# A change to a kernel

A Trainium2 kernel in Tile for eight cores. Each change is traced through the code before it is run; then its result is given, and at the end why.

## The inputs

From the reference program:

~~~python
kernel_name = 'mk_macaron_d2_jaxref_r8_f5cf4f'
~~~

The reference program's inputs, by name, type and shape, before any split over the cores:

~~~text
L0_attn_x: bfloat16 [16, 256, 128]
L0_attn_Wqa: bfloat16 [128, 64]
L0_attn_Wqb: bfloat16 [64, 128]
L0_attn_Wkva: bfloat16 [128, 32]
L0_attn_Wkvb: bfloat16 [32, 64]
L0_attn_Wout: bfloat16 [128, 128]
L0_attn_bout: bfloat16 [128]
L0_ffn_w_gate: bfloat16 [352, 128]
L0_ffn_w_up: bfloat16 [352, 128]
L0_ffn_w_down: bfloat16 [128, 352]
L1_attn_Wqkv: bfloat16 [128, 384]
L1_attn_bqkv: bfloat16 [384]
L1_attn_Wout: bfloat16 [128, 128]
L1_attn_bout: bfloat16 [128]
L1_ffn_router_w: bfloat16 [8, 128]
L1_ffn_w_gate: bfloat16 [8, 128, 512]
L1_ffn_w_up: bfloat16 [8, 128, 512]
L1_ffn_w_down: bfloat16 [8, 512, 128]
~~~

## The kernel

This version passes the check below.

~~~python
import numpy as np
from concourse import mybir
import concourse.bass as bass
F32 = mybir.dt.float32
F32R = mybir.dt.float32r
F16 = mybir.dt.float16
BF16 = mybir.dt.bfloat16
I16 = mybir.dt.int16
OP = mybir.AluOpType
ACT = mybir.ActivationFunctionType
AX = mybir.AxisListType
def input_shard_spec():
    return {"L0_attn_x": (("core_a", "core_b", "hbm"), None, None)}
def _host_consts():
    d = 8
    inv_freq = (1.0 / 10000.0 ** (np.arange(0, d, 2, dtype=np.float32) / d)).astype(np.float32)
    t = np.arange(256, dtype=np.float32)
    fr = np.outer(t, inv_freq).astype(np.float32)
    cos, sin = np.cos(fr), np.sin(fr)
    tab = np.zeros((128, 2, 16), np.float32)
    for tt in range(2):
        c, s = cos[tt * 128:(tt + 1) * 128], sin[tt * 128:(tt + 1) * 128]
        tab[:, tt, 0:8:2] = c
        tab[:, tt, 1:8:2] = c
        tab[:, tt, 8:16:2] = -s
        tab[:, tt, 9:16:2] = s
    return tab.reshape(128, 32)
def kernel(tc, ins, outs):
    nc = tc.nc
    import ml_dtypes
    V, S, G, T = nc.vector, nc.scalar, nc.gpsimd, nc.tensor
    ident_d = nc.inline_tensor(np.eye(128, dtype=np.float32).astype(ml_dtypes.bfloat16), name="ident_c")
    identf_d = nc.inline_tensor(np.eye(128, dtype=np.float32), name="identf_c")
    identh_d = nc.inline_tensor(np.eye(128, dtype=np.float16), name="identh_c")
    rope_d = nc.inline_tensor(_host_consts(), name="rope_c")
    sel = np.zeros((8, 8, 128), np.float32)
    for e in range(8):
        sel[e, e, :] = 1.0
    sel_d = nc.inline_tensor(sel.reshape(8, 1024).astype(ml_dtypes.bfloat16), name="sel_c")
    kk, qq = np.meshgrid(np.arange(128), np.arange(128), indexing="xy")
    NEG = -30000.0
    msk = np.zeros((128, 2, 128), np.float32)
    msk[:, 0, :] = np.where(kk > qq, NEG, 0.0)
    msk[:, 1, :] = np.where(kk < qq, NEG, 0.0)
    msk_d = nc.inline_tensor(msk.reshape(128, 256), name="mask_c")
    import contextlib
    st = contextlib.ExitStack()
    with st:
        cp = st.enter_context(tc.sbuf_pool(name="const", bufs=1))
        wk = st.enter_context(tc.sbuf_pool(name="work", bufs=1))
        ps = st.enter_context(tc.psum_pool(name="psum", bufs=2))
        def sb(shape, dt, name):
            return cp.tile(shape, dt, name=name)
        x_bf = sb([128, 4, 128], BF16, "x_bf")
        nc.sync.dma_start(out=x_bf[:], in_=ins["L0_attn_x"].rearrange("b (t p) e -> p (b t) e", p=128))
        wgu_n = sb([88, 8, 128], BF16, "wgu_n")
        nc.scalar.dma_start(out=wgu_n[:, 0:4, :], in_=ins["L0_ffn_w_gate"].rearrange("(c p) h -> p c h", p=88))
        nc.scalar.dma_start(out=wgu_n[:, 4:8, :], in_=ins["L0_ffn_w_up"].rearrange("(c p) h -> p c h", p=88))
        wd_n = sb([128, 352], BF16, "wd_n")
        nc.sync.dma_start(out=wd_n[:], in_=ins["L0_ffn_w_down"][:, :])
        ident = sb([128, 128], BF16, "ident")
        nc.sync.dma_start(out=ident[:], in_=ident_d[:, :])
        identh = sb([128, 128], F16, "identh")
        nc.sync.dma_start(out=identh[:], in_=identh_d[:, :])
        identf = sb([128, 128], F32, "identf")
        nc.sync.dma_start(out=identf[:], in_=identf_d[:, :])
        rope = sb([128, 2, 16], F32, "rope")
        nc.sync.dma_start(out=rope[:], in_=rope_d[:, :].rearrange("p (t c) -> p t c", t=2))
        wqa = sb([128, 64], BF16, "wqa")
        nc.sync.dma_start(out=wqa[:], in_=ins["L0_attn_Wqa"][:, :])
        wqb = sb([64, 128], BF16, "wqb")
        nc.sync.dma_start(out=wqb[:], in_=ins["L0_attn_Wqb"][:, :])
        wkva = sb([128, 32], BF16, "wkva")
        nc.sync.dma_start(out=wkva[:], in_=ins["L0_attn_Wkva"][:, :])
        wkvb = sb([32, 64], BF16, "wkvb")
        nc.sync.dma_start(out=wkvb[:], in_=ins["L0_attn_Wkvb"][:, :])
        wo0 = sb([128, 128], BF16, "wo0")
        nc.sync.dma_start(out=wo0[:], in_=ins["L0_attn_Wout"][:, :])
        bo0 = sb([1, 128], BF16, "bo0")
        nc.sync.dma_start(out=bo0[:], in_=ins["L0_attn_bout"][None, :])
        wqkv1 = sb([128, 384], BF16, "wqkv1")
        nc.sync.dma_start(out=wqkv1[:], in_=ins["L1_attn_Wqkv"][:, :])
        bq1 = sb([1, 384], BF16, "bq1")
        nc.sync.dma_start(out=bq1[:], in_=ins["L1_attn_bqkv"][None, :])
        wo1 = sb([128, 128], BF16, "wo1")
        nc.sync.dma_start(out=wo1[:], in_=ins["L1_attn_Wout"][:, :])
        bo1 = sb([1, 128], BF16, "bo1")
        nc.sync.dma_start(out=bo1[:], in_=ins["L1_attn_bout"][None, :])
        rw = sb([8, 128], BF16, "rw")
        nc.sync.dma_start(out=rw[:], in_=ins["L1_ffn_router_w"][:, :])
        selt = sb([8, 8, 128], BF16, "selt")
        nc.sync.dma_start(out=selt[:], in_=sel_d[:, :].rearrange("k (e m) -> k e m", e=8))
        maskt = sb([128, 2, 128], F32, "maskt")
        nc.sync.dma_start(out=maskt[:], in_=msk_d[:, :].rearrange("p (t c) -> p t c", t=2))
        mwg = sb([128, 8, 512], BF16, "mwg")
        mwu = sb([128, 8, 512], BF16, "mwu")
        mwd = sb([128, 8, 4, 128], BF16, "mwd")
        for h in range(2):
            es = slice(4 * h, 4 * h + 4)
            nc.sync.dma_start(out=mwg[:, es, :], in_=ins["L1_ffn_w_gate"][es].rearrange("e k f -> k e f"))
            nc.sync.dma_start(out=mwu[:, es, :], in_=ins["L1_ffn_w_up"][es].rearrange("e k f -> k e f"))
            nc.sync.dma_start(out=mwd[:, es], in_=ins["L1_ffn_w_down"][es].rearrange("e (c p) d -> p e c d", p=128))
        ones = sb([128, 512], BF16, "ones")
        V.memset(ones[:], 1.0)
        nhalf = sb([128, 4], F32, "nhalf")
        V.memset(nhalf[:], -0.5)
        zrow = sb([1, 512], BF16, "zrow")
        V.memset(zrow[:], 0.0)
        def bc(ap, n):
            return ap.unsqueeze(len(ap.shape)).to_broadcast(list(ap.shape) + [n])
        def quant(src, dst, P, nb, tag, floor=1e-12, bufs=1):
            amax = wk.tile([128, nb], F32, name="q_amax", tag=tag + "a", bufs=bufs)[:P]
            V.tensor_reduce(out=amax, in_=src, axis=AX.X, op=OP.max, apply_absolute_value=True)
            V.tensor_scalar(out=amax, in0=amax, scalar1=1.0 / 6.0, scalar2=floor, op0=OP.mult, op1=OP.max)
            inv = wk.tile([128, nb], F32, name="q_inv", tag=tag + "i", bufs=bufs)[:P]
            V.tensor_scalar(out=inv, in0=amax, scalar1=1.0 + 2.0 ** -16, scalar2=None, op0=OP.mult)
            V.reciprocal(out=inv, in_=inv)
            xn = wk.tile([128, nb, 16], F32, name="q_xn", tag={"wq1": "P0", "wq2": "P1"}.get(tag, tag + "x"), bufs=bufs)[:P]
            V.tensor_tensor(out=xn, in0=src, in1=bc(inv, 16), op=OP.mult)
            m = wk.tile([128, nb, 16], BF16, name="q_m", tag=tag + "m", bufs=bufs)[:P]
            V.tensor_scalar(out=m.bitcast(I16), in0=xn.bitcast(I16)[:, :, 1::2], scalar1=0x7F80, scalar2=None, op0=OP.bitwise_and)
            V.tensor_scalar(out=m, in0=m, scalar1=1.0, scalar2=96.0, op0=OP.max, op1=OP.mult)
            t = wk.tile([128, nb, 16], BF16, name="q_t", tag=tag + "t", bufs=bufs)[:P]
            V.tensor_tensor(out=t, in0=xn, in1=m, op=OP.add)
            V.tensor_tensor(out=t, in0=t, in1=m, op=OP.subtract)
            V.tensor_tensor(out=dst, in0=t, in1=bc(amax, 16), op=OP.mult)
        wgu_q = sb([88, 8, 128], F32, "wgu_q")
        quant(wgu_n[:].rearrange("p c (b k) -> p (c b) k", k=16), wgu_q[:].rearrange("p c (b k) -> p (c b) k", k=16), 88, 64, "wq1", bufs=1)
        wd_q = sb([128, 352], BF16, "wd_q")
        quant(wd_n[:].rearrange("p (b k) -> p b k", k=16), wd_q[:].rearrange("p (b k) -> p b k", k=16), 128, 22, "wq2", bufs=1)
        wguT = sb([128, 2, 352], F32R, "wguT")
        for c in range(8):
            pt = ps.tile([128, 88], F32, name="pt", tag="big", bufs=3)
            T.transpose(pt[:], wgu_q[:, c, :], identf[:88, :88])
            S.copy(out=wguT[:, c // 4, (c % 4) * 88:(c % 4) * 88 + 88], in_=pt[:])
        wdT = sb([128, 3, 128], BF16, "wdT")
        CH = [(0, 128), (128, 128), (256, 96)]
        for c, (o, n) in enumerate(CH):
            pt = ps.tile([128, 128], BF16, name="pt", tag="big", bufs=3)
            T.transpose(pt[:n, :], wd_q[:, o:o + n], ident[:])
            S.copy(out=wdT[:n, c, :], in_=pt[:n, :])
        w0 = sb([128, 192], F32R, "w0")
        pt = ps.tile([128, 128], BF16, name="pt", tag="big", bufs=3)
        T.transpose(pt[:64, :], wqa[:], ident[:])
        wqaT = sb([64, 128], BF16, "wqaT")
        S.copy(out=wqaT[:], in_=pt[:64, :])
        pt = ps.tile([128, 128], BF16, name="pt", tag="big", bufs=3)
        T.transpose(pt[:32, :], wkva[:], ident[:])
        wkvaT = sb([32, 128], BF16, "wkvaT")
        S.copy(out=wkvaT[:], in_=pt[:32, :])
        pw = ps.tile([128, 512], F32, name="pw", tag="acc")
        T.matmul(pw[:, 0:128], wqaT[:], wqb[:], start=True, stop=True)
        S.copy(out=w0[:, 0:128], in_=pw[:, 0:128])
        pw = ps.tile([128, 512], F32, name="pw", tag="acc")
        T.matmul(pw[:, 0:64], wkvaT[:], wkvb[:], start=True, stop=True)
        S.copy(out=w0[:, 128:192].rearrange("p (c f) -> p f c", c=2), in_=pw[:, 0:64].rearrange("p (f c) -> p f c", c=2))
        wqk1 = sb([128, 2, 4, 4, 32], BF16, "wqk1")
        G.memset(wqk1[:], 0.0)
        bqk1 = sb([1, 2, 4, 4, 32], BF16, "bqk1")
        G.memset(bqk1[:], 0.0)
        for c in range(2):
            G.tensor_copy(out=wqk1[:, c, :, :, 0:8], in_=wqkv1[:, c * 128:(c + 1) * 128].rearrange("p (i j d) -> p i j d", i=4, j=4))
            G.tensor_copy(out=bqk1[:, c, :, :, 0:8], in_=bq1[:, c * 128:(c + 1) * 128].rearrange("p (i j d) -> p i j d", i=4, j=4))
        pb = ps.tile([128, 512], F32, name="pb", tag="acc")
        for c in range(2):
            for i in range(4):
                T.matmul(pb[:, c * 4 + i:c * 4 + i + 1], bqk1[:, c, i].rearrange("p j d -> p (j d)"), ones[0:1, 0:1], start=True, stop=True)
        bcol = sb([128, 8], F32, "bcol")
        V.tensor_copy(out=bcol[:], in_=pb[:, 0:8])
        pbv = ps.tile([128, 512], F32, name="pbv", tag="acc")
        T.matmul(pbv[:, 0:128], bq1[:, 256:384], ones[0:1, 0:128], start=True, stop=True)
        bvb = sb([128, 128], BF16, "bvb")
        V.tensor_copy(out=bvb[:], in_=pbv[:, 0:128])
        bout = sb([128, 2, 128], F32, "bout")
        pbo = ps.tile([128, 512], F32, name="pbo", tag="acc")
        T.matmul(pbo[:, 0:128], ones[0:1, 0:128], bo0[:], start=True, stop=True)
        V.tensor_copy(out=bout[:, 0, :], in_=pbo[:, 0:128])
        pbo = ps.tile([128, 512], F32, name="pbo", tag="acc")
        T.matmul(pbo[:, 0:128], ones[0:1, 0:128], bo1[:], start=True, stop=False)
        T.matmul(pbo[:, 0:128], bvb[:], wo1[:], start=False, stop=True)
        V.tensor_copy(out=bout[:, 1, :], in_=pbo[:, 0:128])
        pt = ps.tile([128, 128], BF16, name="pt", tag="big", bufs=3)
        T.transpose(pt[:, 0:8], rw[:], ident[:8, :8])
        rwT = sb([128, 8], BF16, "rwT")
        S.copy(out=rwT[:], in_=pt[:, 0:8])
        qpad = [sb([128, 2, 5, 4, 32], F16, f"qpad{b}") for b in range(2)]
        vaug0 = [sb([128, 2, 4, 9], F16, f"vaug0{b}") for b in range(2)]
        vaug1 = [sb([128, 2, 16, 9], F16, f"vaug1{b}") for b in range(2)]
        for b in range(2):
            G.memset(qpad[b][:], 0.0)
            G.memset(vaug0[b][:], 1.0)
            G.memset(vaug1[b][:], 1.0)
        lall = sb([128, 4, 32], F32, "lall")
        def wt(shape, dt, name, b, bufs=1):
            return wk.tile(shape, dt, name=name, tag=f"{name}{b}", bufs=bufs)
        def big(shape, dt, name):
            return ps.tile(shape, dt, name=name, tag="big", bufs=3)
        def acc(shape, dt, name):
            return ps.tile(shape, dt, name=name, tag="acc", bufs=2)
        def lnorm(xin, b, dt):
            stt = wt([128, 2, 6], F32, "ln_st", b)
            mv = wt([128, 2, 2], F32, "ln_mv", b)
            for i in range(2):
                V.bn_stats(out=stt[:, i, :], in_=xin[:, i, :])
            for i in range(2):
                V.bn_aggr(out=mv[:, i, :], in_=stt[:, i, :])
            rs = wt([128, 2], F32, "ln_rs", b)
            V.tensor_scalar(out=rs[:], in0=mv[:, :, 1], scalar1=1e-5, scalar2=None, op0=OP.add)
            G.tensor_tensor(out=rs[:], in0=rs[:], in1=nhalf[:, 0:2], op=OP.pow)
            xn = wt([128, 2, 128], dt, "ln_xn" + ("f" if dt == F32 else "b"), b)
            for i in range(2):
                V.tensor_scalar(out=xn[:, i, :], in0=xin[:, i, :], scalar1=mv[:, i, 0:1], scalar2=rs[:, i:i + 1], op0=OP.subtract, op1=OP.mult)
            return xn
        def transp(src, b, f32):
            pt = big([128, 256], F32 if f32 else BF16, "ptx")
            for i in range(2):
                T.transpose(pt[:, i * 128:(i + 1) * 128], src[:, i, :], identf[:] if f32 else ident[:])
            o = wt([128, 256], F32R if f32 else BF16, "xT" + ("f" if f32 else "b"), b)
            S.copy(out=o[:], in_=pt[:])
            return o
        def ffn(b, xin, xout):
            xn = lnorm(xin, b, F32)
            yield
            xq = wt([128, 2, 128], F32, "xq", b)
            quant(xn[:].rearrange("p n (b k) -> p (n b) k", k=16), xq[:].rearrange("p n (b k) -> p (n b) k", k=16), 128, 16, f"qx{b}")
            yield
            xqT = transp(xq, b, True)
            h = wt([128, 2, 352], F32, "ffn_h", b)
            for i in range(2):
                gu = big([128, 2, 512], F32, "gu")
                for c in range(2):
                    T.matmul(gu[:, c, 0:352], xqT[:, i * 128:(i + 1) * 128], wguT[:, c, :], start=True, stop=True)
                th = wt([128, 352], F32, "ffn_t", b, 2)
                S.activation(out=th[:], in_=gu[:, 0, 0:352], func=ACT.Tanh, scale=0.5)
                V.scalar_tensor_tensor(out=h[:, i, :], in0=th[:], scalar=1.0, in1=gu[:, 0, 0:352], op0=OP.add, op1=OP.mult)
                V.tensor_tensor(out=h[:, i, :], in0=h[:, i, :], in1=gu[:, 1, 0:352], op=OP.mult)
                yield
            hq = wt([128, 2, 352], BF16, "ffn_hq", b)
            hqT = wt([128, 2, 3, 128], BF16, "ffn_hqT", b)
            for i in range(2):
                quant(h[:, i].rearrange("p (b k) -> p b k", k=16), hq[:, i].rearrange("p (b k) -> p b k", k=16), 128, 22, f"qh{b}{i}", floor=2e-12)
                pt = big([128, 512], BF16, "pth")
                for c, (o, n) in enumerate(CH):
                    T.transpose(pt[:n, c * 128:(c + 1) * 128], hq[:, i, o:o + n], ident[:])
                S.copy(out=hqT[:, i, 0:2, :], in_=pt[:, 0:256].rearrange("p (c t) -> p c t", c=2))
                S.copy(out=hqT[:96, i, 2, :], in_=pt[:96, 256:384])
                y = acc([128, 128], F32, "ffn_y")
                for c, (o, n) in enumerate(CH):
                    T.matmul(y[:], hqT[:n, i, c, :], wdT[:n, c, :], start=(c == 0), stop=(c == 2))
                V.scalar_tensor_tensor(out=xout[:, i, :], in0=y[:], scalar=0.25, in1=xin[:, i, :], op0=OP.mult, op1=OP.add)
                yield
        def row_max(scores_for):
            mT = wk.tile([128, 4, 256], BF16, name="mT", tag="mT")
            for qb in range(2):
                mpad = wk.tile([128, 4, 4, 32], BF16, name="mpad", tag="mpad")
                V.memset(mpad[:], 0.0)
                mx = wk.tile([128, 4, 4], F32, name="mx", tag="mx")
                for i in range(4):
                    for j in range(4):
                        srow = wk.tile([128, 256], F32, name="srow", tag="srow", bufs=2)
                        nk = scores_for(qb, i, j, srow)
                        V.reduce_max(out=mx[:, i, j:j + 1], in_=srow[:, 0:nk], axis=AX.X)
                V.tensor_scalar(out=mpad[:, :, :, 0], in0=mx[:], scalar1=-1.0, scalar2=None, op0=OP.mult)
                pt = big([128, 512], BF16, "ptm")
                for i in range(4):
                    T.transpose(pt[:, i * 128:(i + 1) * 128], mpad[:, i].rearrange("p j d -> p (j d)"), ident[:])
                S.copy(out=mT[:, :, qb * 128:(qb + 1) * 128], in_=pt[:].rearrange("p (i q) -> p i q", i=4))
            return mT
        def out_proj(av, xb, xout, wo, b, slot):
            l = lall[:, slot, :]
            V.tensor_copy(out=l.rearrange("p (t h) -> p t h", t=2), in_=av[:, :, :, 8])
            r = wt([128, 32], F32, "rl", b)
            V.reciprocal(out=r[:], in_=l)
            O = wt([128, 2, 128], F16, "O", b)
            V.tensor_tensor(out=O[:].rearrange("p t (h d) -> p t h d", d=8), in0=av[:, :, :, 0:8], in1=bc(r[:].rearrange("p (t h) -> p t h", t=2), 8), op=OP.mult)
            pt = big([128, 256], F16, "pto")
            for t in range(2):
                T.transpose(pt[:, t * 128:(t + 1) * 128], O[:, t, :], identh[:])
            OT = wt([128, 256], F16, "OT", b)
            S.copy(out=OT[:], in_=pt[:])
            y = acc([128, 2, 128], F32, "yo")
            for t in range(2):
                T.matmul(y[:, t, :], OT[:, t * 128:(t + 1) * 128], wo[:], start=True, stop=True)
            V.tensor_tensor(out=xout, in0=y[:], in1=xb[:], op=OP.add)
        def attn0(b, xin, xout, safe):
            xn = lnorm(xin, b, F32)
            yield
            xnT = transp(xn, b, True)
            xb = wt([128, 2, 128], F32, "xb", b)
            G.tensor_tensor(out=xb[:], in0=xin, in1=bout[:, 0:1, :].to_broadcast([128, 2, 128]), op=OP.add)
            pq = acc([128, 2, 256], F32, "pq")
            for t in range(2):
                T.matmul(pq[:, t, 0:192], xnT[:, t * 128:(t + 1) * 128], w0[:], start=True, stop=True)
            yield
            r1 = wt([128, 2, 20, 8], F32, "rope1", b)
            r2 = wt([128, 2, 20, 8], F32, "rope2", b)
            qk = pq[:, :, 0:160].rearrange("p t (h d) -> p t h d", d=8)
            V.tensor_tensor(out=r1[:], in0=qk, in1=rope[:, :, 0:8].unsqueeze(2).to_broadcast([128, 2, 20, 8]), op=OP.mult)
            V.tensor_tensor(out=r2[:, :, :, 0:8:2], in0=qk[:, :, :, 1:8:2], in1=rope[:, :, 8:16:2].unsqueeze(2).to_broadcast([128, 2, 20, 4]), op=OP.mult)
            V.tensor_tensor(out=r2[:, :, :, 1:8:2], in0=qk[:, :, :, 0:8:2], in1=rope[:, :, 9:16:2].unsqueeze(2).to_broadcast([128, 2, 20, 4]), op=OP.mult)
            S.copy(out=vaug0[b][:, :, :, 0:8], in_=pq[:, :, 160:192].rearrange("p t (j d) -> p t j d", d=8))
            V.tensor_tensor(out=qpad[b][:, :, 4, :, 0:8], in0=r1[:, :, 16:20, :], in1=r2[:, :, 16:20, :], op=OP.add)
            QT = wt([128, 5, 256], F16, "QT0", b)
            for t in range(2):
                V.tensor_tensor(out=qpad[b][:, t, 0:4, :, 0:8].rearrange("p i j d -> p j i d"),
                                in0=r1[:, t, 0:16, :].rearrange("p (j i) d -> p j i d", j=4),
                                in1=r2[:, t, 0:16, :].rearrange("p (j i) d -> p j i d", j=4), op=OP.add)
                pt = big([128, 640], F16, "ptq")
                for i in range(5):
                    T.transpose(pt[:, i * 128:(i + 1) * 128], qpad[b][:, t, i].rearrange("p j d -> p (j d)"), identh[:])
                S.copy(out=QT[:, :, t * 128:(t + 1) * 128], in_=pt[:].rearrange("p (i q) -> p i q", i=5))
                yield
            sc = 8 ** -0.5
            mT = None
            if safe:
                def scores_for(qb, i, j, srow):
                    pS = big([128, 512], F32, "pS")
                    nk = 128 * (qb + 1)
                    T.matmul(pS[:, 0:nk], QT[32 * j:32 * j + 8, i, qb * 128:(qb + 1) * 128], QT[32 * j:32 * j + 8, 4, 0:nk], start=True, stop=True)
                    if qb:
                        V.tensor_copy(out=srow[:, 0:128], in_=pS[:, 0:128])
                    V.tensor_tensor(out=srow[:, qb * 128:qb * 128 + 128], in0=pS[:, qb * 128:qb * 128 + 128], in1=maskt[:, 0, :], op=OP.add)
                    return nk
                mT = row_max(scores_for)
            Pall = wt([128, 4, 4, 4, 128], BF16, "P", b)
            blocks = ((0, 0), (0, 1), (1, 1))
            for bi, (kb, qb) in enumerate(blocks):
                P = Pall[:, bi]
                for jj in range(2):
                    pS = big([128, 2, 512], F32, "sc0")
                    for j2 in range(2):
                        j = jj * 2 + j2
                        T.matmul(pS[:, j2, :], QT[32 * j:32 * j + 8, 4, kb * 128:(kb + 1) * 128], QT[32 * j:32 * j + 8, 0:4, qb * 128:(qb + 1) * 128], start=True, stop=not safe)
                        if safe:
                            T.matmul(pS[:, j2, :], ones[32 * j:32 * j + 1, 0:128], mT[32 * j:32 * j + 1, :, qb * 128:(qb + 1) * 128], start=False, stop=True)
                    S.activation(out=P[:, jj * 2:jj * 2 + 2].rearrange("p j i q -> p j (i q)"), in_=pS[:], func=ACT.Exp, scale=sc)
                    if kb == qb:
                        pp = P[:, jj * 2:jj * 2 + 2].rearrange("p j i q -> p (j i) q")
                        G.affine_select(out=pp, in_=pp, pattern=[[0, 8], [1, 128]], compare_op=OP.is_ge, fill=0.0, base=0, channel_multiplier=-1)
                    yield
            av = acc([128, 2, 16, 16], F32, "av")
            for j in range(4):
                for i in range(4):
                    h = 4 * j + i
                    T.matmul(av[:, 0, h, 0:9], Pall[:, 0, j, i, :], vaug0[b][:, 0, j, :], start=True, stop=True)
                    T.matmul(av[:, 1, h, 0:9], Pall[:, 1, j, i, :], vaug0[b][:, 0, j, :], start=True, stop=False)
                    T.matmul(av[:, 1, h, 0:9], Pall[:, 2, j, i, :], vaug0[b][:, 1, j, :], start=False, stop=True)
                yield
            out_proj(av, xb, xout, wo0, b, b)
            yield
        def attn1(b, xin, xout, safe):
            xn = lnorm(xin, b, BF16)
            yield
            xnT = transp(xn, b, False)
            xb = wt([128, 2, 128], F32, "xb", b)
            G.tensor_tensor(out=xb[:], in0=xin, in1=bout[:, 1:2, :].to_broadcast([128, 2, 128]), op=OP.add)
            QK = wt([128, 2, 4, 256], F16, "QK1", b)
            for c in (1, 0):
                pq = big([128, 4, 256], F32, "pq1")
                for i in range(4):
                    T.matmul(pq[:, i, :], wqk1[:, c, i].rearrange("p j d -> p (j d)"), xnT[:], start=True, stop=False)
                    T.matmul(pq[:, i, :], bqk1[:, c, i].rearrange("p j d -> p (j d)"), ones[0:1, 0:256], start=False, stop=True)
                (S.copy if c else V.tensor_copy)(out=QK[:, c], in_=pq[:])
            pv = acc([128, 2, 128], F32, "pv1")
            for t in range(2):
                T.matmul(pv[:, t, :], xnT[:, t * 128:(t + 1) * 128], wqkv1[:, 256:384], start=True, stop=True)
            V.tensor_copy(out=vaug1[b][:, :, :, 0:8], in_=pv[:].rearrange("p t (h d) -> p t h d", d=8))
            yield
            sc = float(np.float32(1.0 / np.sqrt(128)))
            mT = None
            if safe:
                def scores_for(qb, i, j, srow):
                    pS = big([128, 512], F32, "pS")
                    T.matmul(pS[:, 0:256], QK[32 * j:32 * j + 8, 0, i, qb * 128:(qb + 1) * 128], QK[32 * j:32 * j + 8, 1, i, :], start=True, stop=True)
                    V.tensor_copy(out=srow[:, qb * 128:qb * 128 + 128], in_=pS[:, qb * 128:qb * 128 + 128])
                    o = 128 * (1 - qb)
                    V.tensor_tensor(out=srow[:, o:o + 128], in0=pS[:, o:o + 128], in1=maskt[:, qb, :], op=OP.add)
                    return 256
                mT = row_max(scores_for)
            Pall = wt([128, 2, 4, 4, 256], BF16, "P", b)
            for i0 in range(0, 4, 2):
                for kb in range(2):
                    for jj in range(2):
                        pS = big([128, 2, 2, 256], F32, "sc1")
                        for di in range(2):
                            i = i0 + di
                            for j2 in range(2):
                                j = jj * 2 + j2
                                T.matmul(pS[:, j2, di, :], QK[32 * j:32 * j + 8, 1, i, kb * 128:(kb + 1) * 128], QK[32 * j:32 * j + 8, 0, i, :], start=True, stop=not safe)
                                if safe:
                                    T.matmul(pS[:, j2, di, :], ones[32 * j:32 * j + 1, 0:128], mT[32 * j:32 * j + 1, i, :], start=False, stop=True)
                        S.activation(out=Pall[:, kb, i0:i0 + 2, jj * 2:jj * 2 + 2, :].rearrange("p i j q -> p j i q"), in_=pS[:], func=ACT.Exp, scale=sc)
                        yield
                    ob = 1 - kb
                    pp = Pall[:, kb, i0:i0 + 2, :, ob * 128:(ob + 1) * 128].rearrange("p i j q -> p (i j) q")
                    sgn = 1 if kb == 0 else -1
                    G.affine_select(out=pp, in_=pp, pattern=[[0, 8], [-sgn, 128]], compare_op=OP.is_ge, fill=0.0, base=0, channel_multiplier=sgn)
            av = acc([128, 2, 16, 16], F32, "av")
            for h in range(16):
                i, j = h // 4, h % 4
                for qb in range(2):
                    for kb in range(2):
                        T.matmul(av[:, qb, h, 0:9], Pall[:, kb, i, j, qb * 128:(qb + 1) * 128], vaug1[b][:, kb, h, :], start=(kb == 0), stop=(kb == 1))
                if h % 4 == 3:
                    yield
            out_proj(av, xb, xout, wo1, b, 2 + b)
            yield
        def moe(b, xin, xout):
            xn = lnorm(xin, b, BF16)
            yield
            xnT = transp(xn, b, False)
            lg = big([128, 2, 8], F32, "lg")
            for i in range(2):
                T.matmul(lg[:, i, :], xnT[:, i * 128:(i + 1) * 128], rwT[:], start=True, stop=True)
            l = wt([128, 2, 8], F32, "l", b)
            V.tensor_copy(out=l[:], in_=lg[:])
            top = wt([128, 2, 8], F32, "top", b)
            for i in range(2):
                V.max(out=top[:, i, :], in_=l[:, i, :])
            sm = wt([128, 2], F32, "sm", b)
            V.tensor_tensor(out=sm[:], in0=top[:, :, 0], in1=top[:, :, 1], op=OP.add)
            d = wt([128, 2, 8], F32, "d", b)
            V.scalar_tensor_tensor(out=d[:], in0=l[:], scalar=2.0, in1=bc(sm[:], 8), op0=OP.mult, op1=OP.subtract)
            th = wt([128, 2, 8], F32, "th", b)
            S.activation(out=th[:], in_=d[:], func=ACT.Tanh, scale=0.5)
            mk = wt([128, 2, 8], F32, "mk", b)
            V.tensor_tensor(out=mk[:], in0=l[:], in1=top[:, :, 1:2].to_broadcast([128, 2, 8]), op=OP.is_ge)
            cw = wt([128, 2, 8], BF16, "cw", b)
            V.scalar_tensor_tensor(out=cw[:], in0=th[:], scalar=1.0, in1=mk[:], op0=OP.add, op1=OP.mult)
            pc = big([128, 256], BF16, "pc")
            for i in range(2):
                T.transpose(pc[:8, i * 128:(i + 1) * 128], cw[:, i, :], ident[:])
            cwT = wt([8, 256], BF16, "cwT", b)
            V.tensor_copy(out=cwT[:], in_=pc[:8, :])
            yield
            y = acc([128, 256], F32, "moe_y")
            T.matmul(y[:], zrow[:, 0:128], zrow[:, 0:256], start=True, stop=False, skip_group_check=True)
            xs = wt([128, 8, 256], BF16, "xs", b)
            for e in range(8):
                if e % 4 == 0:
                    pcb = big([128, 4, 256], F32, "pcb")
                    for k in range(4):
                        T.matmul(pcb[:, k, :], selt[:, e + k, :], cwT[:], start=True, stop=True)
                    V.tensor_tensor(out=xs[:, e:e + 4, :], in0=pcb[:], in1=xnT[:].unsqueeze(1).to_broadcast([128, 4, 256]), op=OP.mult)
                for c2 in range(2):
                    gu = big([128, 2, 2, 256], F32, "gum")
                    for c in range(2):
                        cc = (c2 * 2 + c) * 128
                        T.matmul(gu[:, 0, c, :], mwg[:, e, cc:cc + 128], xnT[:], start=True, stop=True)
                    for c in range(2):
                        cc = (c2 * 2 + c) * 128
                        T.matmul(gu[:, 1, c, :], mwu[:, e, cc:cc + 128], xs[:, e, :], start=True, stop=True)
                    sl = wt([128, 2, 256], BF16, "sl", b, 3)
                    S.activation(out=sl[:], in_=gu[:, 0], func=ACT.Silu)
                    h = wt([128, 2, 256], BF16, "hm", b, 3)
                    V.tensor_tensor(out=h[:], in0=sl[:], in1=gu[:, 1], op=OP.mult)
                    for c in range(2):
                        for i in range(2):
                            T.matmul(y[:, i * 128:(i + 1) * 128], h[:, c, i * 128:(i + 1) * 128], mwd[:, e, c2 * 2 + c, :], start=False, stop=(e == 7 and c2 == 1 and c == 1), skip_group_check=True)
                    yield
            V.scalar_tensor_tensor(out=xout, in0=y[:].rearrange("p (n d) -> p n d", n=2), scalar=0.25, in1=xin, op0=OP.mult, op1=OP.add)
            yield
        def run(*gens):
            live = [(g if isinstance(g, tuple) else (g, 1)) for g in gens]
            while live:
                nxt = []
                for g, n in live:
                    ok = True
                    for _ in range(n):
                        try:
                            next(g)
                        except StopIteration:
                            ok = False
                            break
                    if ok:
                        nxt.append((g, n))
                live = nxt
        xr = [sb([128, 4, 128], F32, f"xr{i}") for i in range(5)]
        fin = sb([128, 4, 128], BF16, "fin")
        def sl_(t, b):
            return t[:, 2 * b:2 * b + 2, :]
        def seq(*gs):
            for g in gs:
                yield from g
        def trunk(safe):
            F1 = [ffn(b, sl_(x_bf, b), sl_(xr[0], b)) for b in range(2)]
            A0 = [attn0(b, sl_(xr[0], b), sl_(xr[1], b), safe) for b in range(2)]
            F2 = [ffn(b, sl_(xr[1], b), sl_(xr[2], b)) for b in range(2)]
            M1 = [moe(b, sl_(xr[2], b), sl_(xr[3], b)) for b in range(2)]
            A1 = [attn1(b, sl_(xr[3], b), sl_(xr[4], b), safe) for b in range(2)]
            M2 = [moe(b, sl_(xr[4], b), sl_(fin, b)) for b in range(2)]
            if safe:
                for b in range(2):
                    run(seq(F1[b], A0[b], F2[b], M1[b], A1[b], M2[b]))
                return
            run(F1[0])
            run((A0[0], 2), F1[1])
            run((A0[1], 2), F2[0])
            run((M1[0], 2), F2[1])
            run(M1[1])
            run(A1[0], A1[1])
            run(M2[0], M2[1])
        trunk(False)
        okt = sb([128, 128], F32, "okt")
        okl = sb([128, 1], F32, "okl")
        lf = lall[:].rearrange("p s c -> p (s c)")
        V.tensor_scalar(out=okt[:], in0=lf, scalar1=1e-25, scalar2=None, op0=OP.is_ge)
        V.scalar_tensor_tensor(out=okt[:], in0=lf, scalar=1e25, in1=okt[:], op0=OP.is_le, op1=OP.mult)
        V.tensor_reduce(out=okl[:], in_=okt[:], axis=AX.X, op=OP.min)
        pk = big([128, 512], F32, "pk")
        onesf = sb([128, 1], F32, "onesf")
        V.memset(onesf[:], 1.0)
        T.matmul(pk[0:1, 0:1], okl[:], onesf[:], start=True, stop=True)
        nok = sb([1, 1], mybir.dt.int32, "nok")
        V.tensor_copy(out=nok[:], in_=pk[0:1, 0:1])
        cnt = nc.values_load(nok[0:1, 0:1], min_val=0, max_val=128)
        with tc.If(cnt < 128):
            trunk(True)
        every = sb([128, 8, 512], BF16, "every")
        with tc.collective(replica_groups=[list(range(8))], shared_outs=[every[:]], sems=1) as cc:
            (recv,) = cc.sems
            cc.remote_dma_broadcast_einops(every[:], fin[:].rearrange("p n d -> p (n d)"), remote_sem=recv, repeat="R p f -> S p R f")
            cc.wait_inc(recv, 16, acquire=[every[:]])
        ov = outs[0].rearrange("(r b) (t p) e -> p r b t e", r=8, p=128)
        for r in range(8):
            eng = nc.sync if r % 2 else nc.scalar
            eng.dma_start(out=ov[:, r], in_=every[:, r, :].rearrange("p (b t e) -> p b t e", b=2, t=2))
~~~

## The check

Each version is built for the chip and then run in the instruction-level simulator with its race detector on. The run must end, and the outputs must be finite and agree with the reference within bounds. A version can fail by a data race, a semaphore race, a deadlock, NaN or inf, wrong values, a read of memory that it has not written, or a refusal by the build. The simulator fills memory that was never written with NaN and refuses most reads of bytes that still belong to an earlier tile. Tile gives a tile its slot at its first write; tiles of one tag take their slots in the order in which the code first writes them, while other ready work may be reordered; a deadlock over slots is found when the kernel is built.

## Change 1, to the kernel above

~~~diff
--- before.py
+++ after.py
@@ -88,8 +88,9 @@
         nc.sync.dma_start(out=bo1[:], in_=ins["L1_attn_bout"][None, :])
         rw = sb([8, 128], BF16, "rw")
         nc.sync.dma_start(out=rw[:], in_=ins["L1_ffn_router_w"][:, :])
-        selt = sb([8, 8, 128], BF16, "selt")
-        nc.sync.dma_start(out=selt[:], in_=sel_d[:, :].rearrange("k (e m) -> k e m", e=8))
+        selt = sb([128, 8, 128], BF16, "selt")
+        G.memset(selt[:], 0.0)
+        nc.sync.dma_start(out=selt[0:8], in_=sel_d[:, :].rearrange("k (e m) -> k e m", e=8))
         maskt = sb([128, 2, 128], F32, "maskt")
         nc.sync.dma_start(out=maskt[:], in_=msk_d[:, :].rearrange("p (t c) -> p t c", t=2))
         mwg = sb([128, 8, 512], BF16, "mwg")
@@ -104,7 +105,7 @@
         V.memset(ones[:], 1.0)
         nhalf = sb([128, 4], F32, "nhalf")
         V.memset(nhalf[:], -0.5)
-        zrow = sb([1, 512], BF16, "zrow")
+        zrow = sb([128, 256], BF16, "zrow")
         V.memset(zrow[:], 0.0)
         def bc(ap, n):
             return ap.unsqueeze(len(ap.shape)).to_broadcast(list(ap.shape) + [n])
@@ -156,17 +157,11 @@
         S.copy(out=w0[:, 128:192].rearrange("p (c f) -> p f c", c=2), in_=pw[:, 0:64].rearrange("p (f c) -> p f c", c=2))
         wqk1 = sb([128, 2, 4, 4, 32], BF16, "wqk1")
         G.memset(wqk1[:], 0.0)
-        bqk1 = sb([1, 2, 4, 4, 32], BF16, "bqk1")
+        bqk1 = sb([128, 2, 4, 4, 32], BF16, "bqk1")
         G.memset(bqk1[:], 0.0)
         for c in range(2):
             G.tensor_copy(out=wqk1[:, c, :, :, 0:8], in_=wqkv1[:, c * 128:(c + 1) * 128].rearrange("p (i j d) -> p i j d", i=4, j=4))
-            G.tensor_copy(out=bqk1[:, c, :, :, 0:8], in_=bq1[:, c * 128:(c + 1) * 128].rearrange("p (i j d) -> p i j d", i=4, j=4))
-        pb = ps.tile([128, 512], F32, name="pb", tag="acc")
-        for c in range(2):
-            for i in range(4):
-                T.matmul(pb[:, c * 4 + i:c * 4 + i + 1], bqk1[:, c, i].rearrange("p j d -> p (j d)"), ones[0:1, 0:1], start=True, stop=True)
-        bcol = sb([128, 8], F32, "bcol")
-        V.tensor_copy(out=bcol[:], in_=pb[:, 0:8])
+            G.tensor_copy(out=bqk1[0:1, c, :, :, 0:8], in_=bq1[:, c * 128:(c + 1) * 128].rearrange("p (i j d) -> p i j d", i=4, j=4))
         pbv = ps.tile([128, 512], F32, name="pbv", tag="acc")
         T.matmul(pbv[:, 0:128], bq1[:, 256:384], ones[0:1, 0:128], start=True, stop=True)
         bvb = sb([128, 128], BF16, "bvb")
@@ -190,7 +185,15 @@
             G.memset(qpad[b][:], 0.0)
             G.memset(vaug0[b][:], 1.0)
             G.memset(vaug1[b][:], 1.0)
+        cwTs = [sb([128, 256], BF16, f"cwT{b}") for b in range(2)]
+        for b in range(2):
+            G.memset(cwTs[b][:], 0.0)
         lall = sb([128, 4, 32], F32, "lall")
+        log = {}
+        def note(key, ins):
+            log.setdefault(key, []).append(ins)
+        def after(x, y):
+            tc.add_manual_dep(x.ins, y.ins.name, mybir.DependencyInfo(mybir.DependencyClass.NoSync, mybir.DependencyReason.DATA), reason="table order")
         def wt(shape, dt, name, b, bufs=1):
             return wk.tile(shape, dt, name=name, tag=f"{name}{b}", bufs=bufs)
         def big(shape, dt, name):
@@ -330,10 +333,10 @@
                     pS = big([128, 2, 512], F32, "sc0")
                     for j2 in range(2):
                         j = jj * 2 + j2
-                        T.matmul(pS[:, j2, :], QT[32 * j:32 * j + 8, 4, kb * 128:(kb + 1) * 128], QT[32 * j:32 * j + 8, 0:4, qb * 128:(qb + 1) * 128], start=True, stop=not safe)
+                        note(("a0p", b, safe), T.matmul(pS[:, j2, :], QT[32 * j:32 * j + 8, 4, kb * 128:(kb + 1) * 128], QT[32 * j:32 * j + 8, 0:4, qb * 128:(qb + 1) * 128], start=True, stop=not safe))
                         if safe:
                             T.matmul(pS[:, j2, :], ones[32 * j:32 * j + 1, 0:128], mT[32 * j:32 * j + 1, :, qb * 128:(qb + 1) * 128], start=False, stop=True)
-                    S.activation(out=P[:, jj * 2:jj * 2 + 2].rearrange("p j i q -> p j (i q)"), in_=pS[:], func=ACT.Exp, scale=sc)
+                    note(("a0", b, safe), S.activation(out=P[:, jj * 2:jj * 2 + 2].rearrange("p j i q -> p j (i q)"), in_=pS[:], func=ACT.Exp, scale=sc))
                     if kb == qb:
                         pp = P[:, jj * 2:jj * 2 + 2].rearrange("p j i q -> p (j i) q")
                         G.affine_select(out=pp, in_=pp, pattern=[[0, 8], [1, 128]], compare_op=OP.is_ge, fill=0.0, base=0, channel_multiplier=-1)
@@ -359,7 +362,7 @@
                 pq = big([128, 4, 256], F32, "pq1")
                 for i in range(4):
                     T.matmul(pq[:, i, :], wqk1[:, c, i].rearrange("p j d -> p (j d)"), xnT[:], start=True, stop=False)
-                    T.matmul(pq[:, i, :], bqk1[:, c, i].rearrange("p j d -> p (j d)"), ones[0:1, 0:256], start=False, stop=True)
+                    T.matmul(pq[:, i, :], bqk1[:, c, i].rearrange("p j d -> p (j d)"), ones[:, 0:256], start=False, stop=True)
                 (S.copy if c else V.tensor_copy)(out=QK[:, c], in_=pq[:])
             pv = acc([128, 2, 128], F32, "pv1")
             for t in range(2):
@@ -386,10 +389,10 @@
                             i = i0 + di
                             for j2 in range(2):
                                 j = jj * 2 + j2
-                                T.matmul(pS[:, j2, di, :], QK[32 * j:32 * j + 8, 1, i, kb * 128:(kb + 1) * 128], QK[32 * j:32 * j + 8, 0, i, :], start=True, stop=not safe)
+                                note(("a1p", b, safe), T.matmul(pS[:, j2, di, :], QK[32 * j:32 * j + 8, 1, i, kb * 128:(kb + 1) * 128], QK[32 * j:32 * j + 8, 0, i, :], start=True, stop=not safe))
                                 if safe:
                                     T.matmul(pS[:, j2, di, :], ones[32 * j:32 * j + 1, 0:128], mT[32 * j:32 * j + 1, i, :], start=False, stop=True)
-                        S.activation(out=Pall[:, kb, i0:i0 + 2, jj * 2:jj * 2 + 2, :].rearrange("p i j q -> p j i q"), in_=pS[:], func=ACT.Exp, scale=sc)
+                        note(("a1", b, safe), S.activation(out=Pall[:, kb, i0:i0 + 2, jj * 2:jj * 2 + 2, :].rearrange("p i j q -> p j i q"), in_=pS[:], func=ACT.Exp, scale=sc))
                         yield
                     ob = 1 - kb
                     pp = Pall[:, kb, i0:i0 + 2, :, ob * 128:(ob + 1) * 128].rearrange("p i j q -> p (i j) q")
@@ -405,7 +408,7 @@
                     yield
             out_proj(av, xb, xout, wo1, b, 2 + b)
             yield
-        def moe(b, xin, xout):
+        def moe(b, xin, xout, key):
             xn = lnorm(xin, b, BF16)
             yield
             xnT = transp(xn, b, False)
@@ -430,11 +433,11 @@
             pc = big([128, 256], BF16, "pc")
             for i in range(2):
                 T.transpose(pc[:8, i * 128:(i + 1) * 128], cw[:, i, :], ident[:])
-            cwT = wt([8, 256], BF16, "cwT", b)
-            V.tensor_copy(out=cwT[:], in_=pc[:8, :])
+            cwT = cwTs[b]
+            V.tensor_copy(out=cwT[0:8, :], in_=pc[:8, :])
             yield
             y = acc([128, 256], F32, "moe_y")
-            T.matmul(y[:], zrow[:, 0:128], zrow[:, 0:256], start=True, stop=False, skip_group_check=True)
+            T.matmul(y[:], ident[:], zrow[:], start=True, stop=False, skip_group_check=True)
             xs = wt([128, 8, 256], BF16, "xs", b)
             for e in range(8):
                 if e % 4 == 0:
@@ -446,12 +449,12 @@
                     gu = big([128, 2, 2, 256], F32, "gum")
                     for c in range(2):
                         cc = (c2 * 2 + c) * 128
-                        T.matmul(gu[:, 0, c, :], mwg[:, e, cc:cc + 128], xnT[:], start=True, stop=True)
+                        note((key, b, "p"), T.matmul(gu[:, 0, c, :], mwg[:, e, cc:cc + 128], xnT[:], start=True, stop=True))
                     for c in range(2):
                         cc = (c2 * 2 + c) * 128
-                        T.matmul(gu[:, 1, c, :], mwu[:, e, cc:cc + 128], xs[:, e, :], start=True, stop=True)
+                        note((key, b, "p"), T.matmul(gu[:, 1, c, :], mwu[:, e, cc:cc + 128], xs[:, e, :], start=True, stop=True))
                     sl = wt([128, 2, 256], BF16, "sl", b, 3)
-                    S.activation(out=sl[:], in_=gu[:, 0], func=ACT.Silu)
+                    note((key, b), S.activation(out=sl[:], in_=gu[:, 0], func=ACT.Silu))
                     h = wt([128, 2, 256], BF16, "hm", b, 3)
                     V.tensor_tensor(out=h[:], in0=sl[:], in1=gu[:, 1], op=OP.mult)
                     for c in range(2):
@@ -486,9 +489,9 @@
             F1 = [ffn(b, sl_(x_bf, b), sl_(xr[0], b)) for b in range(2)]
             A0 = [attn0(b, sl_(xr[0], b), sl_(xr[1], b), safe) for b in range(2)]
             F2 = [ffn(b, sl_(xr[1], b), sl_(xr[2], b)) for b in range(2)]
-            M1 = [moe(b, sl_(xr[2], b), sl_(xr[3], b)) for b in range(2)]
+            M1 = [moe(b, sl_(xr[2], b), sl_(xr[3], b), ("m1", safe)) for b in range(2)]
             A1 = [attn1(b, sl_(xr[3], b), sl_(xr[4], b), safe) for b in range(2)]
-            M2 = [moe(b, sl_(xr[4], b), sl_(fin, b)) for b in range(2)]
+            M2 = [moe(b, sl_(xr[4], b), sl_(fin, b), ("m2", safe)) for b in range(2)]
             if safe:
                 for b in range(2):
                     run(seq(F1[b], A0[b], F2[b], M1[b], A1[b], M2[b]))
@@ -497,24 +500,36 @@
             run((A0[0], 2), F1[1])
             run((A0[1], 2), F2[0])
             run((M1[0], 2), F2[1])
-            run(M1[1])
-            run(A1[0], A1[1])
-            run(M2[0], M2[1])
+            run(A1[0], M1[1])
+            run((A1[1], 1), (M2[0], 2))
+            flag()
+            run(M2[1])
+            m1, m2 = ("m1", False), ("m2", False)
+            after(log[m1, 0][0], log["a0", 1, False][-1])
+            after(log[m1, 1][0], log["a1", 0, False][-1])
+            after(log["a1", 1, False][0], log[m1, 1][-1])
+            after(log[m2, 0][0], log["a1", 1, False][-1])
+            after(log[m1, 0, "p"][0], log["a0p", 1, False][-1])
+            after(log[m1, 1, "p"][0], log["a1p", 0, False][-1])
+            after(log["a1p", 1, False][0], log[m1, 1, "p"][-1])
+            after(log[m2, 0, "p"][0], log["a1p", 1, False][-1])
+        cntv = []
+        def flag():
+            okt = sb([128, 128], F32, "okt")
+            okl = sb([128, 1], F32, "okl")
+            lf = lall[:].rearrange("p s c -> p (s c)")
+            V.tensor_scalar(out=okt[:], in0=lf, scalar1=1e-25, scalar2=None, op0=OP.is_ge)
+            V.scalar_tensor_tensor(out=okt[:], in0=lf, scalar=1e25, in1=okt[:], op0=OP.is_le, op1=OP.mult)
+            V.tensor_reduce(out=okl[:], in_=okt[:], axis=AX.X, op=OP.min)
+            pk = big([128, 512], F32, "pk")
+            onesf = sb([128, 1], F32, "onesf")
+            V.memset(onesf[:], 1.0)
+            T.matmul(pk[0:1, 0:1], okl[:], onesf[:], start=True, stop=True)
+            nok = sb([1, 1], mybir.dt.int32, "nok")
+            V.tensor_copy(out=nok[:], in_=pk[0:1, 0:1])
+            cntv.append(nc.values_load(nok[0:1, 0:1], min_val=0, max_val=128))
         trunk(False)
-        okt = sb([128, 128], F32, "okt")
-        okl = sb([128, 1], F32, "okl")
-        lf = lall[:].rearrange("p s c -> p (s c)")
-        V.tensor_scalar(out=okt[:], in0=lf, scalar1=1e-25, scalar2=None, op0=OP.is_ge)
-        V.scalar_tensor_tensor(out=okt[:], in0=lf, scalar=1e25, in1=okt[:], op0=OP.is_le, op1=OP.mult)
-        V.tensor_reduce(out=okl[:], in_=okt[:], axis=AX.X, op=OP.min)
-        pk = big([128, 512], F32, "pk")
-        onesf = sb([128, 1], F32, "onesf")
-        V.memset(onesf[:], 1.0)
-        T.matmul(pk[0:1, 0:1], okl[:], onesf[:], start=True, stop=True)
-        nok = sb([1, 1], mybir.dt.int32, "nok")
-        V.tensor_copy(out=nok[:], in_=pk[0:1, 0:1])
-        cnt = nc.values_load(nok[0:1, 0:1], min_val=0, max_val=128)
-        with tc.If(cnt < 128):
+        with tc.If(cntv[0] < 128):
             trunk(True)
         every = sb([128, 8, 512], BF16, "every")
         with tc.collective(replica_groups=[list(range(8))], shared_outs=[every[:]], sems=1) as cc:
~~~

### Trace

1. The diff in order.
 - `selt` grows from 8 to 128 partitions, with a GpSimd memset and then a DMA into `selt[0:8]`.
 - `zrow` becomes `[128, 256]`.
 - `bqk1` becomes 128 partitions, with the bias copied to row 0. The `pb`/`bcol` block goes.
 - `cwTs[b]` are two constant tiles `[128, 256]`, zeroed, in place of the work tile `cwT`.
 - `log`, `note` and `after` are added; `after` records NoSync edges.
 - `note` wraps the score matmuls, the Exp activations, the expert gate/up matmuls and the Silu activations.
 - The bias matmul in `attn1` takes `ones[:, 0:256]`. The opening matmul of `moe_y` takes `ident` and `zrow`.
 - `moe` gains `key`.
 - The trunk now runs `run(A1[0], M1[1])`, then `run((A1[1], 1), (M2[0], 2))`, then `flag()`, then `run(M2[1])`, then eight `after` calls. Pool tags `big` (3 slots) and `acc` (2 slots) see a new code order.
 - The flag block moves into `flag()`.

2. `selt`: `G.memset(selt[:], 0.0)` writes all rows and the DMA overwrites rows 0..7. Both write the same tile, so Tile orders them. The matmul `selt[:, e + k, :]` against `cwT[:]` now contracts over 128 rows. Do rows 8..127 of `cwT` hold NaN? `G.memset(cwTs[b][:], 0.0)` covers them, and `V.tensor_copy(out=cwT[0:8, :], ...)` touches only the first eight. The product is 0·0 there, so the sum is unchanged.

3. `bqk1` is zeroed in full and row 0 is filled by the copy into `bqk1[0:1, ...]`. `ones` is `[128, 512]`, all ones. The sum over 128 rows is the bias plus zeros. Partition counts of both matmul operands are 128. `bcol` had no reader in the printed code, so its removal leaves no dangling read.

4. `T.matmul(y[:], ident[:], zrow[:], start=True, ...)`: `ident` is BF16 `[128, 128]`, and `zrow` is `[128, 256]` of zeros. The result is 256 columns of zero, 1 KiB in one bank, with the bits set on the whole output. The Trainium skill, page PSUM, says that later matmuls without `first_mm` then accumulate. This closes.

5. Names. `note(("a0p", b, safe), ...)` is read as `log["a0p", 1, False]`: same tuple. `note((key, b, "p"), ...)` with `key=("m1", False)` is read as `log[m1, 1, "p"]`: same. `flag` and `cntv` are bound before `trunk(False)`, and the safe trunk returns before `flag()`, so `cntv[0]` exists once. `lall` has its four slots written by A0[0], A0[1], A1[0] and A1[1], all emitted before `flag()`. No fault here.

6. `acc` order in `run(A1[0], M1[1])`: `pv1` on trip 2, `moe_y` on trip 3 and held, then `av` after the eight Exp steps, then `yo`. Does `yo` need a third slot? `av` is last read by the `V.tensor_tensor` that builds `O`, before `yo` is written from `OT`. So `av` frees its slot while `moe_y` keeps the other. In isolation this closes.

7. `big` order in `run(A1[0], M1[1])`, one step each per trip.
 - Trip 1: both `lnorm`.
 - Trip 2: A1[0] writes `ptx`, two `pq1` and `pv1`; M1[1] writes `ptx`, `lg` and `pc`.
 - Trip 3: A1[0] writes `sc1` number 1 and its Exp; M1[1] opens `moe_y`, then writes `pcb`, then `gum` number 1 and its Silu.
 - Trip 4: `sc1` number 2, then `gum` number 2.
 - Trip 10: `sc1` number 8 (two `i0`, two `kb`, two `jj`, so 8 in all).
 So the first-write order in tag `big` is sc1#1, pcb, gum#1, sc1#2, gum#2, and so on to sc1#8.

8. The edges over that order. `after(x, y)` calls `tc.add_manual_dep(x.ins, y.ins.name, ...)`; by its name and the reason "table order", x is to come after y. `after(log[m1, 1, "p"][0], log["a1p", 0, False][-1])` makes the first gate matmul of M1[1] wait for the last score matmul of A1[0]. The first is `T.matmul(gu[:, 0, c, :], mwg[...], ...)` with e=0, c2=0, c=0: the very first write of gum#1. The second writes into sc1#8, at i0=2, kb=1, jj=1, di=1, j2=1.

9. Can both hold? Tiles of one tag are first written in the order of the code, so sc1#2 cannot be first written before gum#1 is, and sc1#8 cannot come before it either. gum#1's first write waits for a matmul into sc1#8. gum#1 → sc1#2 → … → sc1#8 → gum#1 is a cycle. It does not depend on timing or on how many slots are free.

10. Could the Silu edge alone be harmless? `after(log[m1, 1][0], log["a1", 0, False][-1])` makes Silu#1 wait for Exp#8. Even if gum#1 were written, it would hold its slot unread until Exp#8. gum#2 would also be written and held behind Silu#1 on the other side of sc1#2, and gum#3 after that. Three `big` slots full of `gum` leave none for sc1#5. That is a second block over the same stretch, by slots.

11. Could the edge run the other way, y after x? Then `after(log["a1", 1, False][0], log[m1, 1][-1])` would make the last Silu of M1[1] wait for the first Exp of A1[1]. A1[1] reads `sl_(xr[3], 1)`, written by the last `V.scalar_tensor_tensor` of M1[1], which needs `moe_y` complete and so that last Silu. That is a data cycle. Either direction closes a ring.

12. The same pattern in `run((A1[1], 1), (M2[0], 2))`: M2[0] makes two steps per trip, so gum#1 comes on trip 2, while A1[1]'s first `sc1` comes on trip 3. `after(log[m2, 0, "p"][0], log["a1p", 1, False][-1])` again puts an earlier first write of `big` behind later ones. By contrast `after(log[m1, 0, "p"][0], log["a0p", 1, False][-1])` runs along the code order, since A0[1] is emitted before M1[0], and so does `after(log["a1p", 1, False][0], log[m1, 1, "p"][-1])`.

13. Weighing. The operand changes to 128 rows, the zeroed tiles and the moved flag hold up. The ordering edges against interleaved code order form a cycle with the first-write order of tag `big`, certain on every schedule and met while the kernel is scheduled, before any data is computed. The forecast is a deadlock found at build, at gum#1 of M1[1] against sc1#8 of A1[0].

Verdict before the run: it deadlocks (chance of passing: 5 in 100).

### Result

The version deadlocked.

~~~text
concourse.bass_interp.DeadlockException: Deadlock detected!
Core 0, ins I-1336, InstMatmult from kernel.py::452 deadlocked waiting for instruction I-1469, InstMatmult from kernel.py::392 to start in instruction I-1336
Core 0, ins I-1337, InstMatmult from kernel.py::452 deadlocked waiting for instruction I-1336, InstMatmult from kernel.py::452 to start in instruction I-1337
Core 0, ins I-1338, InstMatmult from kernel.py::455 deadlocked waiting for instruction I-1336, InstMatmult from kernel.py::452 to start in instruction I-1338
Core 0, ins I-1338, InstMatmult from kernel.py::455 deadlocked waiting for instruction I-1337, InstMatmult from kernel.py::452 to start in instruction I-1338
Core 0, ins I-1339, InstMatmult from kernel.py::455 deadlocked waiting for instruction I-1338, InstMatmult from kernel.py::455 to start in instruction I-1339
Core 0, ins I-1341, InstActivation from kernel.py::457 deadlocked waiting for instruction I-1339, InstMatmult from kernel.py::455 to complete in instruction I-1341
Core 0, ins I-1341, InstActivation from kernel.py::457 deadlocked waiting for instruction I-1336, InstMatmult from kernel.py::452 to complete in instruction I-1341
Core 0, ins I-1341, InstActivation from kernel.py::457 deadlocked waiting for instruction I-1338, InstMatmult from /
~~~

## Trying a fix

Step 9 found this ring: I-1336, line 452, is likely M1[1]'s first gate matmul, and I-1469, line 392, A1[0]'s last score matmul. I-1337 to I-1341 wait behind it. The cut message shows only this pair; step 12's second `run` carries the same slip.

~~~diff
--- before.py
+++ after.py
@@ -501,6 +501,6 @@
             run((A0[1], 2), F2[0])
             run((M1[0], 2), F2[1])
-            run(A1[0], M1[1])
-            run((A1[1], 1), (M2[0], 2))
+            run((A1[0], 5), M1[1])
+            run((A1[1], 5), (M2[0], 2))
             flag()
             run(M2[1])
~~~

Scores end at step 10 of `attn1`, experts begin at step 3 of `moe`. With five steps per trip, sc1#8 precedes gum#1 in both runs, so all eight edges point forward. In `acc`, `moe_y` of M2[0] holds one slot while `av` and then `yo` use the other. The hidden risks are the early `values_load` and the widened operands, never yet run to an end; they look sound, so a pass is likely. Chance of passing: 84 in 100.

The patched version passed the check.

The pass confirms that the two counts cure the ring with all eight edges kept; the second count was not tested alone, and nothing ran on a chip. `A1[0]` now writes its last five steps before `M1[1]` opens `moe_y`, so that interleaving is given up. For "I-1337 to I-1341 wait behind it", the message shows four: I-1337, I-1338, I-1339 and I-1341. The code shows no further place to mend.

## Why change 1 failed

The check's text gives the rule: tiles of one tag are first written in code order. An edge that makes an earlier tile's first writer wait for any write to a later tile therefore cannot be met. Here the edge names the last of the four score matmuls into `sc1` 8, and none of the four can come before the first write of `gum` 1. Before the change, `run(M1[1])` stood before `run(A1[0], A1[1])`, `run(M2[0], M2[1])` came after both, and no manual edges existed.

On a chip. The build stops while the instructions are being ordered, so no program exists and nothing reaches a chip.

The trace in hindsight. Steps 7 to 9 decided it, and their trip table holds when recounted.

Step 10 is false in one number: "leave none for sc1#5". The order is `sc1` 3, `gum` 3, `sc1` 4, so with three `gum` tiles held the first tile without a slot is `sc1` 4. That side argument was not needed.

Step 8 read the edge's direction from a name; the message settles it, so step 11's reverse case does not arise. Step 12's second conflict, `M2[0]` against `A1[1]`, stands in the failing code; the message does not reach it, and the patched version lacks it.

To carry over. When ordering edges are added between interleaved generators that share a pool tag, list the tag's first writes in code order and check that no edge makes an earlier tile's first writer wait, directly or through other instructions, for any write or read of a later tile. Check also that no edge holds back the last use of earlier tiles until a later tile that needs one of their slots has been written.
